# AdaLN-modulated layer: gated recurrent linear attention followed by a token-shift feed-forward

A Trainium2 kernel in raw Bass, and a series of changes to it. Each change is traced through the code, then its result is given.

After a setup phase that prepares weights and modulation vectors, `attend` and then `ffn` walk over `NB` = 32 blocks of `TB` = 256 tokens, with the first two and last two bodies unrolled around a `Fori`. In each phase the tensor engine puts products and transposes into PSUM banks, the scalar and vector engines take them to SBUF, gpsimd adds the residual, and the sync queue loads and stores blocks. In `attend` the scores within a chunk are built in `A` from a diagonal and seven levels of merges, and a state `S` is carried between blocks. The matrix products made by `product` are split into high and low parts, with three matmuls per step. Order between engines comes from semaphores, whose expected counts are computed from the block number.

## The inputs

The reference program's inputs, by name, type and shape:

~~~text
L0_attn_x: float32 [2, 4096, 512]
L0_attn_wq: float32 [512, 512]
L0_attn_wk: float32 [512, 512]
L0_attn_wv: float32 [512, 512]
L0_attn_wo: float32 [512, 512]
L0_attn_wg1: float32 [512, 128]
L0_attn_wg2: float32 [128, 512]
L0_attn_norm_w: float32 [512]
L0_ffn_W_r: float32 [512, 512]
L0_ffn_W_k: float32 [512, 512]
L0_ffn_W_v: float32 [512, 512]
L0_ffn_mu_r: float32 [512]
L0_ffn_mu_k: float32 [512]
L0_c: float32 [2, 512]
L0_wmod: float32 [512, 3072]
~~~

## The kernel

This version passes the check below. Parts that the changes do not touch are left out, as marked.

~~~python
import concourse.bass as bass
from concourse import mybir
from contextlib import ExitStack
F32 = mybir.dt.float32
F32R = mybir.dt.float32r
I32 = mybir.dt.int32
ALU = mybir.AluOpType
ACT = mybir.ActivationFunctionType
P = 128
B, T, E = 2, 4096, 512
H = 4
KT = E // P
TB = 256
NC = TB // P
NB = B * T // TB
BPB = NB // B
G = H * NC
LEVELS = [1, 2, 4, 8, 16, 32, 64]
NL = len(LEVELS) + 1
NM = 8
NU = len(LEVELS)
EPS = 1e-5
FLOOR = 0.25
QSCALE = float(2 * P) ** -0.5
XS = 4
def adaln_kernel(nc, x, wq, wk, wv, wo, wg1, wg2, norm_w, W_r, W_k, W_v, mu_r, mu_k, c, wmod, out):
    xf = x.rearrange("b t e -> (b t) e")
    of = out.rearrange("b t e -> (b t) e")
    x2d = nc.dram_tensor("x2_scratch", (B * T, E), F32, kind="Internal").ap()
    def sb(ctx, name, shape, dt=F32):
        return ctx.enter_context(nc.sbuf_tensor(name, shape, dt))
    def sem(ctx, name):
        return ctx.enter_context(nc.semaphore(name))
    def wait(eng, s, value):
        if not isinstance(value, int) or value > 0:
            eng.wait_ge(s, value)
    with ExitStack() as top:
        bank = [top.enter_context(nc.psum_tensor(f"bank{n}", [P, 512], F32)) for n in range(6)]
        lvl2 = top.enter_context(nc.psum_tensor("lvl2", [P, 1024], F32))
# ... lines 40 to 54 left out
        W = {}
# ... lines 56 to 71 left out
def slot(n):
    return bass.ds(n % XS, 1)
# ... lines 74 to 80 left out
def ln_stats(dve, ln, n, half, par):
    dve.wait_ge(ln["x_in"][par], 16 * (half + 1))
    for ch in range(NC):
        last = dve.bn_stats(ln["st"][:, ch, :], chunk(ln, n, ch))
    last.then_inc(ln["stat"], 1)
def ln_var(dve, ln, n):
    for ch in range(NC):
        last = dve.bn_aggr(ln["mv"][:, ch, :], ln["st"][:, ch, :])
    last.then_inc(ln["var"], 1)
    dve.wait_ge(ln["var"], n + 1)
    dve.tensor_scalar(ln["ve"][:, :], ln["mv"][:, :, 1], EPS, None, ALU.add).then_inc(ln["ve_ready"], 1)
# ... lines 92 to 100 left out
def setup(nc, sb, sem, wait, env):
# ... lines 102 to 104 left out
    GATES = (2, 5)
    COLS = (1, 0, 4, 3)
    ORDER = (1, 0, 2, 5, 4, 3)
    with ExitStack() as ctx:
# ... lines 109 to 136 left out
        with nc.Block() as block:
            @block.sync
            def _(sp):
                sp.dma_start(vrows[0:B * KT, :], c.rearrange("b (k p) -> (b k) p", p=P)).then_inc(small_in, 16)
                vector_load(sp, 1, env["mu_r"])
                for n, v in enumerate(ORDER):
                    if n == 5:
                        sp.wait_ge(mod_ready, 1)
                    sp.dma_start(mod_raw[n][:, :, :], wmod[:, v * E:(v + 1) * E].rearrange("(k p) n -> p k n", p=P)
                                 ).then_inc(mod_in[v], 16)
                    if n == 1:
                        ln_load(sp, ln, env["xf"], 0, 0)
                ln_load(sp, ln, env["xf"], 1, 1)
# ... lines 150 to 212 left out
            def _(dve):
                dve.wait_ge(vec_turned, 1)
                dve.tensor_copy(env["vec"][:, :], bank[5][:, 0:(B + 3) * KT]).then_inc(vec_sb, 1)
                dve.wait_ge(sig_ready, 1)
                dve.tensor_tensor(out=csil[:, :, :].rearrange("p b k -> p (b k)"), in0=cT, in1=csig[:, :], op=ALU.mult).then_inc(silu_ready, 1)
                def low(name, n):
                    dve.wait_ge(hi_done, n)
                    hi, lo = W[name]
                    dve.tensor_tensor(out=lo[:, :, :], in0=raw[name][:, :, :], in1=hi[:, :, :].bitcast(F32), op=ALU.subtract)
                def cols(n):
                    dve.wait_ge(cols_ready, n + 1)
                    half = mcol[:, 2 * n:2 * n + 2, :, :]
                    dve.tensor_copy(half.rearrange("p v k b -> p (v k b)"), lvl2[:, n * 2 * KT * B:(n + 1) * 2 * KT * B]).then_inc(mcopy, 1)
                    dve.wait_ge(mcopy, n + 1)
                    for b in range(B):
# ... lines 228 to 243 left out
                dve.tensor_tensor(out=raw["o"][:, :, :], in0=raw["o"][:, :, :],
                                  in1=mean_sb[:, :, :].to_broadcast([P, KT, E]), op=ALU.subtract).then_inc(wo_centred, 1)
                dve.wait_ge(row_sb, 4)
                for n, v in enumerate(GATES):
# ... lines 248 to 251 left out
                dve.wait_ge(mag, 1)
                dve.tensor_scalar(gmag[:, :, :], gmag[:, :, :], FLOOR, None, ALU.max).then_inc(mag, 1)
                dve.wait_ge(mag, 2)
                dve.scalar_tensor_tensor(out=gmag[:, :, :], in0=gsgn[:, :, :], scalar=-1.0, in1=gmag[:, :, :],
                                         op0=ALU.add, op1=ALU.mult).then_inc(gate_rows, 1)
                for n, name in enumerate(("v", "g1", "g2", "o"), 3):
                    low(name, n)
# ... lines 259 to 262 left out
            def _(pe):
                pe.wait_ge(const_set, 3)
                pe.wait_ge(small_in, 64)
                n = (B + 3) * KT
                pe.transpose(bank[5][:, 0:n], vrows[:, :], ident[0:n, 0:n]).then_inc(vec_turned, 1)
                pe.wait_ge(silu_ready, 1)
                def mod_rows(n):
# ... lines 270 to 274 left out
                def mod_cols(n):
                    pe.wait_ge(row_sb, 2 if n == 0 else 6)
                    wait(pe, mcopy, n)
                    for q in range(2):
# ... lines 279 to 300 left out
def attend(nc, sb, sem, wait, env):
# ... lines 302 to 305 left out
    with ExitStack() as ctx:
# ... lines 307 to 312 left out
        K = [sb(ctx, f"K{n}", [P, G, P]) for n in range(2)]
        f = sb(ctx, "f", [P, G, P])
        V = [sb(ctx, f"V{n}", [P, NC, E]) for n in range(2)]
# ... lines 316 to 319 left out
        A = sb(ctx, "A", [P, G, P])
        Kt = sb(ctx, "Kt", [P, NC, H, P])
        S = [sb(ctx, f"S{n}", [P, H, P]) for n in range(NC)]
# ... lines 323 to 335 left out
        def run(eng, start, body):
            start()
            body(0, 0, True, True, False)
            body(0, 1, True, True, True)
            with eng.Fori(1, NB // 2 - 1) as half:
                body(half, 0, True, True, True)
                body(half, 1, True, True, True)
            body(NB // 2 - 1, 0, True, False, True)
            body(NB // 2 - 1, 1, False, False, True)
        def level_bank(idx):
            return lbank[idx % 2]
        NEAR = [(slice(0, 4), lvl2[:, :].rearrange("p (b c) -> p b c", b=2)[:, :, 0:3 * P]),
                (slice(4, 6), bank[3][:, :].rearrange("p (b c) -> p b c", b=1)[:, :, 0:3 * P]),
                (slice(6, 8), bank[4][:, :].rearrange("p (b c) -> p b c", b=1)[:, :, 0:3 * P])]
        with nc.Block() as block:
            @block.sync
            def _(sp):
                def store(n, par):
                    wait(sp, x2_sb, 2 * (n + 1))
                    sp.dma_start(x2d[rows(n), :].rearrange("(c p) e -> p c e", p=P),
                                 xs[:, slot(n), :].rearrange("p a (c e) -> p (a c) e", c=NC)).then_inc(x_out[par], 16)
                def body(half, par, has_next, has_next2, has_prev):
                    n = 2 * half + par
                    if has_next2:
                        wait(sp, x_out[par], 16 * half)
                        sp.wait_ge(ln["stat"], n + 1)
                        ln_load(sp, ln, xf, n + 2, par)
                    if not has_next:
                        for q in range(2):
                            sp.wait_ge(x_out[q], 16 * (NB // 2 - 1))
                            ln_load(sp, ln2, x2d, q, q)
                    if has_prev:
                        store(n - 1, 1 - par)
                run(sp, lambda: None, body)
                store(NB - 1, (NB - 1) % 2)
            @block.gpsimd
            def _(pool):
                def carry(ticks):
                    wait(pool, ticked, ticks)
                    pool.tensor_tensor(out=tick[:, :], in0=mhalf[:, 0:1], in1=mhalf[:, 0:1], op=ALU.mult).then_inc(ticked, 1)
                def rstd_o(n):
                    pool.wait_ge(ve_o, n + 1)
                    pool.tensor_tensor(out=rso[:, :], in0=veo[:, :], in1=mhalf[:, :], op=ALU.pow).then_inc(rstdo, 1)
                def h_low(n):
                    wait(pool, h_hi, n + 1)
                    pool.tensor_tensor(out=hT[1][:, :, :], in0=hF[:, :, :], in1=hT[0][:, :, :].bitcast(F32),
                                       op=ALU.subtract).then_inc(h_lo, 1)
                def add(n, ch):
                    wait(pool, y_sb, 2 * n + ch + 1)
                    carry(2 * n + ch)
                    dst = xs[:, slot(n), ch * E:(ch + 1) * E].rearrange("p a e -> p (a e)")
                    pool.tensor_tensor(out=dst, in0=dst, in1=y[:, ch, :], op=ALU.add).then_inc(x2_sb, 1)
                def start():
                    h_low(0)
                    ln_rstd(pool, ln, mhalf, 1)
                    h_low(1)
# ... lines 392 to 409 left out
            def _(act):
                def h_affine(n):
                    wait(act, h_lo, n)
                    for k in range(KT):
# ... lines 414 to 416 left out
                        act.activation(hF[:, k, :], src, ACT.Identity, scale=scl[0][:, bass.ds(n, 1), k],
                                       bias=sft[0][:, bass.ds(n, 1), k]).then_inc(h_full, 1)
                def q_gate(n, par, pair):
                    act.wait_ge(mm["q"], 2 * n + pair + 1)
# ... lines 421 to 430 left out
                def g1_high(n):
                    act.wait_ge(mm["g1"], n + 1)
                    act.copy(g1[0][:, :], bank[2][:, 0:TB]).then_inc(g1_hi, 1)
                def gate(n, par, ch):
                    wait(act, sto_s, 2 * (n - 1))
                    act.wait_ge(mm["gate"], 2 * n + ch + 1)
                    act.activation(og[par][:, ch, :], bank[ch][:, :], ACT.Sigmoid).then_inc(gate_sb, 1)
                def start():
                    for n, src in enumerate((env["W_r"], env["W_k"])):
                        act.dma_start(ffn_raw[n][:, :, :], src.rearrange("(k p) n -> p k n", p=P)).then_inc(w_in, 16)
                    h_affine(0)
                    for pair in range(2):
                        q_gate(0, 0, pair)
                    for pair in range(2):
                        k_and_f(0, 0, pair)
                    for ch in range(NC):
                        v_copy(0, 0, ch)
                    g1_high(0)
                    for ch in range(NC):
                        gate(0, 0, ch)
                    h_affine(1)
                def body(half, par, has_next, has_next2, has_prev):
# ... lines 453 to 463 left out
                    act.wait_ge(mm["lvl"], NL * n + 7)
                    act.wait_ge(merged, NM * (n + 1))
                    src = level_bank(6).rearrange("p (g t) -> p g t", g=G)
                    for q in range(2):
# ... lines 468 to 489 left out
            def _(dve):
# ... lines 491 to 493 left out
                def q_silu(n, par, pair):
                    dve.wait_ge(q_sig, 2 * n + pair + 1)
                    dst = Q[par][:, 4 * pair:4 * pair + 4, :]
                    dve.scalar_tensor_tensor(out=dst, in0=bank[2 + pair][:, :].rearrange("p (g t) -> p g t", t=P), scalar=QSCALE, in1=dst,
                                             op0=ALU.mult, op1=ALU.mult).then_inc(q_sb, 1)
                def f_signed(n, par, pair):
                    dve.wait_ge(k_f, 2 * n + pair + 1)
                    dst = f[:, 4 * pair:4 * pair + 4, :].rearrange("p g t -> p (g t)")
                    wait(dve, f_sb, 2 * n + pair)
                    dve.tensor_scalar(eq[:, :], dst, 0.5, 2.0, ALU.is_equal, ALU.mult).then_inc(f_eq, 1)
                    dve.wait_ge(f_eq, 2 * n + pair + 1)
                    dve.scalar_tensor_tensor(out=dst, in0=eq[:, :], scalar=-1.0, in1=dst,
                                             op0=ALU.add, op1=ALU.mult).then_inc(f_sb, 1)
                def q_odd(n, par):
                    dve.wait_ge(f_sb, 2 * (n + 1))
                    dve.wait_ge(q_sb, 2 * (n + 1))
                    dve.tensor_tensor(out=Qo[par], in0=Q[par][:, :, 1::2], in1=f[:, :, 1::2], op=ALU.mult).then_inc(qodd, 1)
                def g1_low(n):
                    dve.wait_ge(g1_hi, n + 1)
                    dve.tensor_tensor(out=g1[1][:, :], in0=bank[2][:, 0:TB], in1=g1[0][:, :].bitcast(F32),
                                      op=ALU.subtract).then_inc(g1_lo, 1)
                def ogt_low(n, ch):
                    dve.wait_ge(ogt_hi, 2 * n + ch + 1)
                    dve.tensor_tensor(out=ogT[1][:, ch, :, :].rearrange("p k t -> p (k t)"), in0=bank[ch][:, :],
                                      in1=ogT[0][:, ch, :, :].rearrange("p k t -> p (k t)").bitcast(F32),
                                      op=ALU.subtract).then_inc(ogt_lo, 1)
                def wo_scale(n, ch, b):
                    dve.wait_ge(mm["wo"], 2 * n + ch + 1)
                    dve.wait_ge(rstdo, n + 1)
                    wait(dve, x2_sb, 2 * (n - 1) + ch + 1)
                    dve.scalar_tensor_tensor(out=y[:, ch, :], in0=bank[3 - 2 * ch][:, :], scalar=rso[:, ch:ch + 1],
                                             in1=gab[:, bass.ds(b, 1), :].rearrange("p a e -> p (a e)"),
                                             op0=ALU.mult, op1=ALU.mult).then_inc(y_sb, 1)
                def tots(par, m):
                    cnt = G * P // m
                    off = G * P - 2 * cnt
                    t = f[:, :, :].rearrange("p g t -> p (g t)") if m == 1 else Tot[:, off:off + cnt]
                    return t.rearrange("p (n two) -> p n two", two=2)
                def level_update(n, par, m, idx, has_next2):
                    nb = G * P // (2 * m)
                    t = tots(par, m)
                    if m == 1:
                        dve.wait_ge(mm["lvl"], NL * n + 2)
                        dve.wait_ge(qodd, n + 1)
                        dve.wait_ge(merged, NM * n + 1)
                        tq, tk = Q[par].rearrange("p g (n two) -> p g n two", two=2), K[par][:, :, 0::2]
                        fe = f[:, :, 0::2]
                        dve.tensor_tensor(out=tq[:, :, :, 1], in0=Qo[par], in1=fe, op=ALU.mult)
                        dve.tensor_tensor(out=tq[:, :, :, 0], in0=tq[:, :, :, 0], in1=fe, op=ALU.mult)
                        dve.tensor_tensor(out=tk, in0=tk, in1=f[:, :, 1::2], op=ALU.mult).then_inc(level, 1)
                        first_merge(0).then_inc(merged, 1)
                        diagonal(1)
                        diagonal(2).then_inc(merged, 1)
                        dve.wait_ge(merged, NM * n + 3)
                        dve.tensor_tensor(out=Tot[:, 0:G * P // 2].rearrange("p (g n) -> p g n", g=G), in0=fe, in1=f[:, :, 1::2], op=ALU.mult)
                        first_merge(1)
                        first_merge(2).then_inc(merged, 1)
                        return
                    cnt2 = G * P // (2 * m)
                    off2 = G * P - 2 * cnt2
                    dve.wait_ge(mm["lvl"], NL * n + idx + 1)
                    dve.wait_ge(level, NU * n + idx - 1)
                    if idx <= 5:
                        dve.wait_ge(merged, NM * n + idx + 2)
                    if m == 64 and has_next2:
                        dve.wait_ge(ln["stat"], n + 3)
                    dve.tensor_tensor(out=Tot[:, off2:off2 + cnt2], in0=t[:, :, 0], in1=t[:, :, 1], op=ALU.mult)
                    q = Q[par].rearrange("p g (n two m) -> p g n two m", two=2, m=m)[:, :, :, 1, :]
                    tq = t[:, :, 0:1].rearrange("p (g n) one -> p g n one", g=G).to_broadcast([P, G, nb // G, m])
                    k = K[par][:, :, :].rearrange("p g t -> p (g t)").rearrange("p (n two m) -> p n two m", two=2, m=m)[:, :, 0, :]
                    dve.tensor_tensor(out=q, in0=q, in1=tq, op=ALU.mult)
                    dve.tensor_tensor(out=k, in0=k, in1=t[:, :, 1:2].to_broadcast([P, nb, m]), op=ALU.mult).then_inc(level, 1)
                def level_merge(n, m, idx):
                    nb = 64 // m
                    dst = A[:, :, :].rearrange("p g (n two m) -> p g n two m", two=2, m=m)[:, :, :, 1, :]
                    src = level_bank(idx).rearrange("p (g n m) -> p g n m", g=G, m=m)
                    msk = masks[:, idx - 1, :].rearrange("p (n m) -> p n m", m=m).unsqueeze(1).to_broadcast([P, G, nb, m])
                    dve.copy_predicated(dst, msk, src).then_inc(merged, 1)
                def diagonal(part):
                    groups, src = NEAR[part]
                    nb = src.shape[1]
                    return dve.tensor_tensor(out=A[:, groups, :].rearrange("p (b g) t -> p b g t", b=nb),
                                             in0=src.rearrange("p b (g t) -> p b g t", g=2)[:, :, :, 0:P],
                                             in1=ident[:, :].unsqueeze(1).unsqueeze(1).to_broadcast([P, nb, 2, P]), op=ALU.mult)
                def first_merge(part):
                    groups, src = NEAR[part]
                    nb = src.shape[1]
                    return dve.copy_predicated(A[:, groups, :].rearrange("p (b g) (n two) -> p b g n two", b=nb, two=2)[:, :, :, :, 1],
                                               masks[:, 0, :].unsqueeze(1).unsqueeze(1).to_broadcast([P, nb, 2, P // 2]),
                                               src.rearrange("p b (g t) -> p b g t", g=2)[:, :, :, P:P + P // 2])
                def gated_var(n):
                    for ch in range(NC):
                        last = dve.bn_aggr(mvo[:, ch, :], sto[:, ch, :])
                    last.then_inc(varo, 1)
                    dve.wait_ge(varo, n + 1)
                    dve.tensor_scalar(veo[:, :], mvo[:, :, 1], EPS, None, ALU.add).then_inc(ve_o, 1)
                def start():
                    dve.memset(S[0][:, :, :], 0.0)
                    dve.memset(lvl2[:, :], 0.0)
                    ln_stats(dve, ln, 1, 0, 1)
                    dve.wait_ge(ln["stat"], 2)
                    ln_var(dve, ln, 1)
                    h_high(0)
                    dve.wait_ge(mm["t1"], 2)
                    ln_apply(dve, ln, 1)
                    for pair in range(2):
                        q_silu(0, 0, pair)
                    for pair in range(2):
                        f_signed(0, 0, pair)
                    q_odd(0, 0)
                    g1_low(0)
                    h_high(1)
                def body(half, par, has_next, has_next2, has_prev):
                    n = 2 * half + par
                    prev_b = (n - 1) // BPB if has_prev else 0
                    dve.wait_ge(mm["lvl"], NL * n + 1)
                    wait(dve, sto_s, 2 * n)
                    wait(dve, mm["o"], 2 * n)
                    wait(dve, merged_act, 2 * n)
                    diagonal(0).then_inc(merged, 1)
                    if has_prev:
                        gated_var(n - 1)
                    for idx, m in enumerate(LEVELS, 1):
                        level_update(n, par, m, idx, has_next2)
                        if m == 1 and has_prev:
                            ogt_low(n - 1, 0)
                            ogt_low(n - 1, 1)
                        if 1 < m <= 16:
                            level_merge(n, m, idx)
                        if has_next and m in (2, 4):
                            q_silu(n + 1, 1 - par, m // 4)
                        if has_next and m in (8, 16):
                            f_signed(n + 1, 1 - par, m // 16)
                        if has_next and m == 16:
                            q_odd(n + 1, 1 - par)
                        if has_next2 and m == 32:
                            ln_stats(dve, ln, n + 2, half + 1, par)
                        if has_next2 and m == 64:
                            ln_var(dve, ln, n + 2)
                    if has_next2:
# ... lines 634 to 639 left out
                    def gated(ch):
                        dve.wait_ge(mm["o"], 2 * n + ch + 1)
                        dve.wait_ge(gate_sb, 2 * n + ch + 1)
                        bk = bank[2]
                        dve.tensor_tensor(out=og[par][:, ch, :], in0=bk[:, :], in1=og[par][:, ch, :], op=ALU.mult).then_inc(og_sb, 1)
                    def gated_stats(ch):
                        dve.wait_ge(og_sb, 2 * n + ch + 1)
                        dve.bn_stats(sto[:, ch, :], og[par][:, ch, :]).then_inc(sto_s, 1)
                    gated(0)
                    dve.wait_ge(mm["ds"], 2 * n + 1)
                    dve.wait_ge(level, NU * (n + 1))
                    wait(dve, s_flag, n)
# ... lines 652 to 655 left out
                    last.then_inc(s_mid, 1)
                    dve.wait_ge(mm["ds"], 2 * n + 2)
                    dve.wait_ge(s_mid, n + 1)
                    for h in range(H):
# ... lines 660 to 662 left out
                    dve.wait_ge(s_new, n + 1)
                    dve.tensor_scalar(S[0][:, :, :], S[0][:, :, :], flags[:, bass.ds(n + 1, 1)], None, ALU.mult).then_inc(s_flag, 1)
                    gated_stats(0)
                    if has_next2:
# ... lines 667 to 684 left out
            def _(pe):
                def product(dst, lhs, rhs, steps):
                    terms = [(a, b, s) for s in range(steps) for a, b in ((0, 0), (0, 1), (1, 0))]
                    for t, (a, b, s) in enumerate(terms):
                        last = pe.matmul(dst, lhs(a, s), rhs(b, s), start=(t == 0), stop=(t == len(terms) - 1))
                    return last
                def t1(n):
                    pe.wait_ge(ln["xn_ready"], n + 1)
                    for k in range(KT):
                        for ch in range(NC):
                            col = (k % 2) * TB + ch * P
                            last = pe.transpose(bank[5 - 5 * (k // 2)][:, col:col + P], xn[:, ch, k * P:(k + 1) * P], ident[:, :])
                        if k % 2:
                            last.then_inc(mm["t1"], 1)
                def rows_of(name, pair, first, key):
                    for o in range(2):
                        h = 2 * pair + o
                        last = product(bank[first + pair][:, o * TB:(o + 1) * TB],
                                       lambda a, s: W[name][a][:, s, h * P:(h + 1) * P], lambda b, s: hT[b][:, s, :], KT)
                    last.then_inc(mm[key], 1)
# ... lines 705 to 707 left out
                def g1_rows():
                    product(bank[2][:, 0:TB], lambda a, s: W["g1"][a][:, s, :], lambda b, s: hT[b][:, s, :], KT).then_inc(mm["g1"], 1)
                def gate_rows(ch):
                    product(bank[ch][:, :], lambda a, s: g1[a][:, ch * P:(ch + 1) * P],
                            lambda b, s: W["g2"][b][:, s, :], 1).then_inc(mm["gate"], 1)
                def t2(n, par, ch):
# ... lines 714 to 716 left out
                    last.then_inc(mm["t2"], 1)
                def wo_rows(n, ch):
                    pe.wait_ge(ogt_lo, 2 * n + ch + 1)
                    product(bank[3 - 2 * ch][:, :], lambda a, s: ogT[a][:, ch, s, :],
                            lambda b, s: W["o"][b][:, s, :], KT).then_inc(mm["wo"], 1)
                def start():
                    t1(0)
                    pe.wait_ge(h_lo, 1)
                    for pair in range(2):
                        rows_of("q", pair, 2, "q")
                    pe.wait_ge(h_full, 4)
                    for pair in range(2):
                        rows_of("k", pair, 4, "k")
                    for ch in range(NC):
                        v_rows(ch)
                    pe.wait_ge(q_sb, 1)
                    g1_rows()
                    pe.wait_ge(g1_lo, 1)
                    pe.wait_ge(v_sb, 2)
                    for ch in range(NC):
                        gate_rows(ch)
                    pe.wait_ge(k_f, 2)
                    pe.wait_ge(gate_sb, 1)
                    t1(1)
                def body(half, par, has_next, has_next2, has_prev):
                    n = 2 * half + par
                    q, k = Q[par], K[par]
                    def level_product(idx):
                        m = LEVELS[idx - 1]
                        pe.wait_ge(level, NU * n + idx - 1)
                        pe.wait_ge(merged, NM * n + (2 if idx <= 3 else idx + 1))
                        dst = level_bank(idx)
                        for g in range(G):
                            if m <= 16:
                                for b in range(2):
                                    part = dst[64 * b:64 * b + 64, g * 64 + 32 * b:g * 64 + 32 * b + 32]
                                    tokens = slice(64 * b, 64 * b + 64)
                                    rhs = q[:, g, tokens].rearrange("p (n two m) -> p n two m", two=2, m=m)[:, :, 1, :]
                                    last = pe.matmul(part.rearrange("p (n m) -> p n m", m=m), k[:, g, tokens], rhs,
                                                     start=True, stop=True)
                            elif m == 32:
                                for b in range(2):
                                    last = pe.matmul(dst[64 * b:64 * b + 32, g * 64 + 32 * b:g * 64 + 32 * b + 32],
                                                     k[:, g, 64 * b:64 * b + 32], q[:, g, 64 * b + 32:64 * b + 64], start=True, stop=True)
                            else:
                                last = pe.matmul(dst[0:64, g * 64:(g + 1) * 64], k[:, g, 0:64], q[:, g, 64:128], start=True, stop=True)
                        last.then_inc(mm["lvl"], 1)
# ... lines 764 to 777 left out
                            pe.wait_ge(h_full, 4 * (n + 2))
                        t2(n - 1, 1 - par, 0)
                        wait(pe, y_sb, 2 * (n - 1))
                        t2(n - 1, 1 - par, 1)
                    if has_next:
                        pe.wait_ge(h_lo, n + 2)
                        wait(pe, og_sb, 2 * n)
                        rows_of("q", 0, 2, "q")
                    level_product(2)
                    if has_next:
                        pe.wait_ge(merged, NM * n + 4)
                        rows_of("q", 1, 2, "q")
                    else:
                        pe.wait_ge(merged, NM * n + 4)
                        wo_rows(n - 1, 0)
                    level_product(3)
                    if has_next:
                        rows_of("k", 0, 4, "k")
                    else:
                        wo_rows(n - 1, 1)
                    level_product(4)
                    if has_next:
                        pe.wait_ge(h_full, 4 * (n + 2))
                        rows_of("k", 1, 4, "k")
                    level_product(5)
                    if has_next:
                        pe.wait_ge(gate_sb, 2 * (n + 1))
                        wait(pe, ogt_lo, 2 * n)
                        v_rows(0)
                    level_product(6)
                    if has_next:
                        v_rows(1)
                    level_product(7)
                    if has_next:
                        pe.wait_ge(q_sb, 2 * (n + 2))
                        g1_rows()
                    if has_prev and has_next:
                        wait(pe, s_mid, n)
                        wo_rows(n - 1, 0)
                    pe.wait_ge(level, NU * (n + 1))
                    if has_next:
                        pe.wait_ge(k_f, 2 * (n + 2))
                    for ch in range(NC):
                        for h in range(H):
                            last = pe.transpose(bank[4 + ch][:, h * P:(h + 1) * P], k[:, h * NC + ch, :], ident[:, :])
                        last.then_inc(mm["kt"], 1)
                    if has_next:
                        pe.wait_ge(g1_lo, n + 2)
                        for ch in range(NC):
# ... lines 827 to 845 left out
                    for ch in range(NC):
                        pe.wait_ge(kt_sb, 2 * n + ch + 1)
                        if ch == 1:
                            pe.wait_ge(kt_sb, 2 * n + 1)
                        for h in range(H):
                            last = pe.matmul(bank[3 + ch][:, h * P:(h + 1) * P], Kt[:, ch, h, :], V[par][:, ch, h * P:(h + 1) * P],
                                             start=True, stop=True)
                        last.then_inc(mm["ds"], 1)
                    if has_next2:
                        pe.wait_ge(kt_sb, 2 * (n + 1))
                        pe.wait_ge(gate_sb, 2 * (n + 1) + 1)
                        t1(n + 2)
                    if has_prev and has_next:
                        pe.wait_ge(gate_sb, 2 * (n + 2))
                        wo_rows(n - 1, 1)
                    pe.wait_ge(s_mid, n + 1)
                    pe.wait_ge(og_sb, 2 * n + 1)
                    output(1)
                run(pe, start, body)
                pe.wait_ge(y_sb, 2 * (NB - 1))
                for ch in range(NC):
                    t2(NB - 1, (NB - 1) % 2, ch)
                for ch in range(NC):
                    pe.wait_ge(s_mid, NB)
                    if ch == 1:
                        pe.wait_ge(ogt_lo, 2 * NB)
                    wo_rows(NB - 1, ch)
def ffn(nc, sb, sem, wait, env):
# ... lines 874 to 878 left out
    KK, TT, RR, FV = bank8[0:2], bank8[2:4], bank8[4:6], bank8[6:8]
    with ExitStack() as ctx:
        W = {n: [sb(ctx, f"f{n}_{part}", [P, KT, E], F32R) for part in ("hi", "lo")] for n in "rkv"}
        raw = {"r": ffn_raw[0], "k": ffn_raw[1], "v": sb(ctx, "v_raw", [P, KT, E])}
        v_in = sem(ctx, "v_in")
        TURNS = [(name, u) for name in "krv" for u in range(KT)]
        TURN_BANK = [bank8[n] for n in (0, 1, 6, 7, 4, 5, 6, 7, 6, 7, 6, 7)]
# ... lines 886 to 904 left out
        def run(eng, start, body):
            start()
            body(0, 0, True, True, False)
            body(0, 1, True, True, True)
            with eng.Fori(1, NB // 2 - 1) as half:
                body(half, 0, True, True, True)
                body(half, 1, True, True, True)
            body(NB // 2 - 1, 0, True, False, True)
            body(NB // 2 - 1, 1, False, False, True)
        with nc.Block() as block:
            @block.sync
            def _(sp):
                def store(n, par):
                    wait(sp, x3, 2 * (n + 1))
                    sp.dma_start(of[rows(n), :].rearrange("(c p) e -> p c e", p=P),
                                 xs[:, slot(n), :].rearrange("p a (c e) -> p (a c) e", c=NC)).then_inc(x_out[par], 16)
                def start():
                    for q in range(2):
                        sp.wait_ge(x2_out[q], 16 * (NB // 2))
                def body(half, par, has_next, has_next2, has_prev):
                    n = 2 * half + par
                    if has_next2:
                        wait(sp, x_out[par], 16 * half)
                        sp.wait_ge(ln["stat"], n + 1)
                        ln_load(sp, ln, x2d, n + 2, par)
                    if has_prev:
                        store(n - 1, 1 - par)
                run(sp, start, body)
                store(NB - 1, (NB - 1) % 2)
                for q in range(2):
                    sp.wait_ge(x_out[q], 16 * (NB // 2))
            @block.gpsimd
            def _(pool):
                def carry(ticks):
                    wait(pool, ticked, ticks)
                    pool.tensor_tensor(out=tick[:, :], in0=mhalf[:, 0:1], in1=mhalf[:, 0:1], op=ALU.mult).then_inc(ticked, 1)
                def start():
                    ln_rstd(pool, ln, mhalf, 1)
                def body(half, par, has_next, has_next2, has_prev):
                    n = 2 * half + par
                    if has_next2:
                        ln_rstd(pool, ln, mhalf, n + 2)
                    for ch in range(NC):
                        pool.wait_ge(r_sig, 2 * n + ch + 1)
                        carry(4 * n + ch)
                        pool.tensor_tensor(out=r[:, ch, :], in0=r[:, ch, :],
                                           in1=gab[:, bass.ds(n // BPB + B, 1), :].rearrange("p a e -> p (a e)"),
                                           op=ALU.mult).then_inc(r_gb, 1)
                    for ch in range(NC):
                        pool.wait_ge(rv, 2 * n + ch + 1)
                        carry(4 * n + 2 + ch)
                        pool.tensor_tensor(out=chunk(ln, n, ch), in0=chunk(ln, n, ch), in1=r[:, ch, :], op=ALU.add).then_inc(x3, 1)
                run(pool, start, body)
            @block.scalar
            def _(act):
                def h_affine(n):
                    wait(act, halo, n + 1)
                    for k in range(KT):
                        if k % 2 == 0:
                            act.wait_ge(mm["t"], 2 * n + k // 2 + 1)
                        last = act.activation(h2[:, k, 1:TB + 1], TT[k // 2][:, (k % 2) * TB:(k % 2 + 1) * TB], ACT.Identity,
                                              scale=scl[1][:, bass.ds(n, 1), k], bias=sft[1][:, bass.ds(n, 1), k])
                    last.then_inc(h_sb, 1)
                def high(n, name):
                    ready, used, part, full, done = ((xk_f, "k", xk, xk32, xk_hi) if name == "k" else
# ... lines 970 to 978 left out
                def start():
                    act.dma_start(raw["v"][:, :, :], env["W_v"].rearrange("(k p) n -> p k n", p=P)).then_inc(v_in, 16)
                    h_affine(0)
                    weights_high(range(0, 4))
                    high(0, "k")
                    weights_high(range(4, 8))
                    high(0, "r")
# ... lines 986 to 1000 left out
                    if not has_prev:
                        weights_high(range(10, 12))
                    for ch in range(NC):
                        act.wait_ge(mm["r"], 2 * n + ch + 1)
                        wait(act, x3, 2 * n)
                        act.activation(r[:, ch, :], RR[ch][:, :], ACT.Sigmoid).then_inc(r_sig, 1)
                    if has_next:
                        high(n + 1, "k")
                        high(n + 1, "r")
                run(act, start, body)
            @block.vector
            def _(dve):
                def shift(n, name):
                    if name == "k":
                        dve.wait_ge(h_sb, n + 1)
                        dve.tensor_tensor(out=dd[:, :, :], in0=h2[:, :, 1:TB + 1], in1=h2[:, :, 0:TB], op=ALU.subtract).then_inc(diff, 1)
                        dve.wait_ge(diff, n + 1)
                    dst, mu, s = (xk32, muk, xk_f) if name == "k" else (xr32, mur, xr_f)
                    for k in range(KT):
                        last = dve.scalar_tensor_tensor(out=dst[:, k, :], in0=dd[:, k, :], scalar=mu[:, k:k + 1],
                                                        in1=h2[:, k, 0:TB], op0=ALU.mult, op1=ALU.add)
                    last.then_inc(s, 1)
                    if name == "r":
                        dve.wait_ge(xr_f, n + 1)
                        dve.tensor_scalar(h2[:, :, 0:1], h2[:, :, TB:TB + 1], flags[:, bass.ds(n + 1, 1)], None,
                                          ALU.mult).then_inc(halo, 1)
                def low(n, name):
                    part, full, hi_s, lo_s = (xk, xk32, xk_hi, xk_lo) if name == "k" else (xr, xr32, xr_hi, xr_lo)
                    dve.wait_ge(hi_s, n + 1)
                    dve.tensor_tensor(out=part[1][:, :, :], in0=full[:, :, :], in1=part[0][:, :, :].bitcast(F32),
                                      op=ALU.subtract).then_inc(lo_s, 1)
                def weights_low(turns):
                    for t in turns:
                        name, u = TURNS[t]
                        hi, lo = W[name]
                        dve.wait_ge(wt_hi, t + 1)
                        dve.tensor_tensor(out=lo[:, u, :], in0=TURN_BANK[t][:, :], in1=hi[:, u, :].bitcast(F32),
                                          op=ALU.subtract).then_inc(wt_lo, 1)
                def start():
                    dve.memset(h2[:, :, 0:1], 0.0).then_inc(halo, 1)
                    shift(0, "k")
                    weights_low(range(0, 4))
                    low(0, "k")
                    shift(0, "r")
                    weights_low(range(4, 8))
                    low(0, "r")
                    ln_stats(dve, ln, 1, 0, 1)
                    dve.wait_ge(ln["stat"], 2)
                    ln_var(dve, ln, 1)
                    dve.wait_ge(mm["t"], 2)
                    ln_apply(dve, ln, 1)
                def body(half, par, has_next, has_next2, has_prev):
                    n = 2 * half + par
                    for pair in range(2):
                        part = rl[:, 2 * pair:2 * pair + 2, :]
                        dve.wait_ge(relu, 2 * n + pair + 1)
                        dve.tensor_tensor(out=part, in0=part, in1=part, op=ALU.mult).then_inc(sq, 1)
                    if not has_prev:
                        weights_low(range(8, 10))
                    for pair in range(2):
                        part = rl[:, 2 * pair:2 * pair + 2, :]
                        dve.wait_ge(ka_hi, 2 * n + pair + 1)
                        dve.tensor_tensor(out=ka[1][:, 2 * pair:2 * pair + 2, :], in0=part,
                                          in1=ka[0][:, 2 * pair:2 * pair + 2, :].bitcast(F32), op=ALU.subtract).then_inc(ka_lo, 1)
                    if not has_prev:
                        weights_low(range(10, 12))
                    if has_next2:
                        ln_stats(dve, ln, n + 2, half + 1, par)
                    if has_next:
                        if has_next2:
                            dve.wait_ge(ln["stat"], n + 3)
                        shift(n + 1, "k")
                        shift(n + 1, "r")
                        if has_next2:
                            ln_var(dve, ln, n + 2)
                        low(n + 1, "k")
                        low(n + 1, "r")
                    if has_next2:
                        dve.wait_ge(mm["t"], 2 * (n + 2))
                        ln_apply(dve, ln, n + 2)
                    for ch in range(NC):
                        dve.wait_ge(mm["v"], 2 * n + ch + 1)
                        dve.wait_ge(r_gb, 2 * n + ch + 1)
                        dve.tensor_tensor(out=r[:, ch, :], in0=FV[ch][:, :], in1=r[:, ch, :], op=ALU.mult).then_inc(rv, 1)
                run(dve, start, body)
            @block.tensor
            def _(pe):
                def product(dst, lhs, rhs, steps):
                    terms = [(a, b, s) for s in range(steps) for a, b in ((0, 0), (0, 1), (1, 0))]
                    for t, (a, b, s) in enumerate(terms):
                        last = pe.matmul(dst, lhs(a, s), rhs(b, s), start=(t == 0), stop=(t == len(terms) - 1))
                    return last
                def transposes(n):
                    pe.wait_ge(ln["xn_ready"], n + 1)
                    wait(pe, h_sb, n)
                    for k in range(KT):
                        for ch in range(NC):
# ... lines 1098 to 1109 left out
                def start():
                    transposes(0)
                    pe.wait_ge(w_in, 32)
                    turn(range(0, 8))
                    pe.wait_ge(wt_lo, 4)
# ... lines 1115 to 1144 left out
_INS = ['L0_attn_x', 'L0_attn_wq', 'L0_attn_wk', 'L0_attn_wv', 'L0_attn_wo', 'L0_attn_wg1', 'L0_attn_wg2', 'L0_attn_norm_w',
        'L0_ffn_W_r', 'L0_ffn_W_k', 'L0_ffn_W_v', 'L0_ffn_mu_r', 'L0_ffn_mu_k', 'L0_c', 'L0_wmod']
def kernel(**inputs):
# ... lines 1148 to 1153 left out
    for name in _INS:
        a = _np.ascontiguousarray(inputs[name])
        arrays[f"in_{name}"] = a
        args.append(nc.dram_tensor(f"in_{name}", a.shape, _mybir.dt.from_np(a.dtype), kind="ExternalInput").ap())
    args.append(nc.dram_tensor("out_0", (B, T, E), _mybir.dt.float32, kind="ExternalOutput").ap())
# ... lines 1159 to 1162 left out
~~~

## The check

Each version is built for the chip and then run in the instruction-level simulator with its race detector on. The run must end, and the outputs must be finite and agree with the reference within bounds. A version can fail by a data race (a PSUM bank conflict among them), a semaphore race, a deadlock, NaN or inf, wrong values, a read of memory that it has not written, or a refusal by the build. The simulator fills memory that was never written with NaN and refuses most reads of bytes that still belong to an earlier tile.

## Change 1, to the kernel above

This one passes the check and is taken as given; some later changes start from it.

~~~diff
--- before.py
+++ after.py
@@ -787,14 +787,9 @@
                     if has_next:
                         pe.wait_ge(merged, NM * n + 4)
                         rows_of("q", 1, 2, "q")
-                    else:
-                        pe.wait_ge(merged, NM * n + 4)
-                        wo_rows(n - 1, 0)
                     level_product(3)
                     if has_next:
                         rows_of("k", 0, 4, "k")
-                    else:
-                        wo_rows(n - 1, 1)
                     level_product(4)
                     if has_next:
                         pe.wait_ge(h_full, 4 * (n + 2))
@@ -811,7 +806,7 @@
                     if has_next:
                         pe.wait_ge(q_sb, 2 * (n + 2))
                         g1_rows()
-                    if has_prev and has_next:
+                    if has_prev:
                         wait(pe, s_mid, n)
                         wo_rows(n - 1, 0)
                     pe.wait_ge(level, NU * (n + 1))
@@ -855,8 +850,9 @@
                         pe.wait_ge(kt_sb, 2 * (n + 1))
                         pe.wait_ge(gate_sb, 2 * (n + 1) + 1)
                         t1(n + 2)
-                    if has_prev and has_next:
-                        pe.wait_ge(gate_sb, 2 * (n + 2))
+                    if has_prev:
+                        if has_next:
+                            pe.wait_ge(gate_sb, 2 * (n + 2))
                         wo_rows(n - 1, 1)
                     pe.wait_ge(s_mid, n + 1)
                     pe.wait_ge(og_sb, 2 * n + 1)
~~~

## Change 2, to the kernel above

~~~diff
--- before.py
+++ after.py
@@ -1010,20 +1010,19 @@
                 run(act, start, body)
             @block.vector
             def _(dve):
-                def shift(n, name):
-                    if name == "k":
-                        dve.wait_ge(h_sb, n + 1)
-                        dve.tensor_tensor(out=dd[:, :, :], in0=h2[:, :, 1:TB + 1], in1=h2[:, :, 0:TB], op=ALU.subtract).then_inc(diff, 1)
-                        dve.wait_ge(diff, n + 1)
-                    dst, mu, s = (xk32, muk, xk_f) if name == "k" else (xr32, mur, xr_f)
-                    for k in range(KT):
-                        last = dve.scalar_tensor_tensor(out=dst[:, k, :], in0=dd[:, k, :], scalar=mu[:, k:k + 1],
-                                                        in1=h2[:, k, 0:TB], op0=ALU.mult, op1=ALU.add)
-                    last.then_inc(s, 1)
-                    if name == "r":
-                        dve.wait_ge(xr_f, n + 1)
-                        dve.tensor_scalar(h2[:, :, 0:1], h2[:, :, TB:TB + 1], flags[:, bass.ds(n + 1, 1)], None,
-                                          ALU.mult).then_inc(halo, 1)
+                def shift(n):
+                    dve.wait_ge(h_sb, n + 1)
+                    prev = h2[:, :, 0:TB]
+                    dve.tensor_tensor(out=dd[:, :, :], in0=h2[:, :, 1:TB + 1], in1=prev, op=ALU.subtract).then_inc(diff, 1)
+                    dve.wait_ge(diff, n + 1)
+                    for dst, mu, s in ((xk32, muk, xk_f), (xr32, mur, xr_f)):
+                        for k in range(KT):
+                            last = dve.scalar_tensor_tensor(out=dst[:, k, :], in0=dd[:, k, :], scalar=mu[:, k:k + 1],
+                                                            in1=h2[:, k, 0:TB], op0=ALU.mult, op1=ALU.add)
+                        last.then_inc(s, 1)
+                    dve.wait_ge(xr_f, n + 1)
+                    dve.tensor_scalar(h2[:, :, 0:1], h2[:, :, TB:TB + 1], flags[:, bass.ds(n + 1, 1)], None,
+                                      ALU.mult).then_inc(halo, 1)
                 def low(n, name):
                     part, full, hi_s, lo_s = (xk, xk32, xk_hi, xk_lo) if name == "k" else (xr, xr32, xr_hi, xr_lo)
                     dve.wait_ge(hi_s, n + 1)
@@ -1038,10 +1037,9 @@
                                           op=ALU.subtract).then_inc(wt_lo, 1)
                 def start():
                     dve.memset(h2[:, :, 0:1], 0.0).then_inc(halo, 1)
-                    shift(0, "k")
+                    shift(0)
                     weights_low(range(0, 4))
                     low(0, "k")
-                    shift(0, "r")
                     weights_low(range(4, 8))
                     low(0, "r")
                     ln_stats(dve, ln, 1, 0, 1)
@@ -1069,8 +1067,7 @@
                     if has_next:
                         if has_next2:
                             dve.wait_ge(ln["stat"], n + 3)
-                        shift(n + 1, "k")
-                        shift(n + 1, "r")
+                        shift(n + 1)
                         if has_next2:
                             ln_var(dve, ln, n + 2)
                         low(n + 1, "k")
~~~

The two calls of `shift` per block become one that computes `xk32`, then `xr32`, then the halo column, so that in `start` all three precede `weights_low(range(0, 4))`. Two things are to be checked: whether column 0 of `h2` is overwritten only after every `xk32` and `xr32` read of it, and whether the new order in `start` leaves each wait among the vector, scalar and tensor engines satisfiable.

`shift(n)` reads column 0 of `h2` in nine instructions: the `dd` subtraction, four for `xk32` and four for `xr32`, each with `in1=h2[:, k, 0:TB]`. The ninth raises `xr_f`, and `dve.wait_ge(xr_f, n + 1)` stands before the `tensor_scalar` that writes column 0. The Trainium skill's PSUM page states that VectorE's queue is strict FIFO and that an increment attached to an engine instruction fires on its completion, so the nine reads precede the write. That write takes `halo` to n + 2, the count for which `h_affine(n + 1)` waits before it refills columns 1 to `TB`.

In `body` the emitted sequence is unchanged. In `start` the only wait of `shift(0)` on another engine is `h_sb` at 1. It comes from `h_affine(0)`, which stands on the scalar queue before any `weights_high` and needs `halo` at 1, raised by the memset, and `transposes(0)`, the tensor engine's first call. `diff` and `xr_f` are raised by the vector engine itself. The `weights_low` and `low` calls keep their mutual order, so `wt_lo` reaches 4 as needed, `xk_f` rises where it did before, and `xr_f` rises sooner.

Verdict: it passes the check.

Result: the version passed the check.

## Change 3, on top of change 1

~~~diff
--- before.py
+++ after.py
@@ -850,9 +850,8 @@
                         pe.wait_ge(kt_sb, 2 * (n + 1))
                         pe.wait_ge(gate_sb, 2 * (n + 1) + 1)
                         t1(n + 2)
-                    if has_prev:
-                        if has_next:
-                            pe.wait_ge(gate_sb, 2 * (n + 2))
+                    if has_prev and has_next:
+                        pe.wait_ge(gate_sb, 2 * (n + 2))
                         wo_rows(n - 1, 1)
                     pe.wait_ge(s_mid, n + 1)
                     pe.wait_ge(og_sb, 2 * n + 1)
~~~

The call `wo_rows(n - 1, 1)` after the `mm["ds"]` products goes back under `has_prev and has_next`, together with its `gate_sb` wait. Two things are to be checked: whether `mm["wo"]` reaches every count that `wo_scale` waits for, through the last block and the tail, and whether `bank[1]` holds the product of the right block and chunk each time `wo_scale` reads it.

`NB` is 32, so the last body has n = 31 with `has_next` False. Each `wo_rows` call raises `mm["wo"]` by one. The chunk 0 call runs in blocks 1 to 31, which gives 31 increments; the chunk 1 call now runs in blocks 1 to 30, which gives 30. The tensor engine leaves the loop with `mm["wo"]` at 61.

`wo_scale` for block 30, chunk 1 waits for 2 * 30 + 1 + 1 = 62, and only after that wait does it raise `y_sb`, which therefore stands at 61. In the tail, `pe.wait_ge(y_sb, 2 * (NB - 1))` needs 62 and stands before both `t2` calls and the last two `wo_rows` calls, the only ones left to raise `mm["wo"]`. The vector engine waits for the tensor engine, and the tensor engine for the vector engine. Gpsimd's `add(30, 1)` also waits for `y_sb` at 62, so `x2_sb` stays at 61 and `store(30, ...)` cannot start.

For chunk 1, `bank[3 - 2 * ch]` is `bank[1]`, and block 30's product is never issued into it. That is a second fault: the 62nd increment would belong to block 31's product in `bank[3]`. The circle closes before that product is issued.

Verdict: it deadlocks.

Result: the version deadlocked.

~~~text
DeadlockException: Deadlock detected!
simulate(): machine quiescent with 7 timeline(s) still parked — deadlock:
  Core 0: DVE waits for PE, PE waits for DVE.
  The program has branches, so an instruction said to be still to come may never run.
  Core 0: DVE is stuck at I-1838 (EventSemaphore, just before kernel.py:524): mm_wo (Sem160) is 61 and must be >= 62. PE I-4073 (Matmult, kernel.py:689) would add 1, but comes 21 instructions after I-4050, where PE is stuck; 1 more instruction would add to it.
  Core 0: PE is stuck at I-4050 (EventSemaphore, just before kernel.py:716): y_sb (Sem185) is 61 and must be >= 62. DVE I-1839 (TensorScalarPtr, kernel.py:524) would add 1, but comes 1 instruction after I-1838, where DVE is stuck; 2 more instructions would add to it.
[cut]
~~~

## Change 4, on top of change 1

~~~diff
--- before.py
+++ after.py
@@ -589,7 +589,6 @@
                     dve.tensor_scalar(veo[:, :], mvo[:, :, 1], EPS, None, ALU.add).then_inc(ve_o, 1)
                 def start():
                     dve.memset(S[0][:, :, :], 0.0)
-                    dve.memset(lvl2[:, :], 0.0)
                     ln_stats(dve, ln, 1, 0, 1)
                     dve.wait_ge(ln["stat"], 2)
                     ln_var(dve, ln, 1)
@@ -610,7 +609,8 @@
                     wait(dve, sto_s, 2 * n)
                     wait(dve, mm["o"], 2 * n)
                     wait(dve, merged_act, 2 * n)
-                    diagonal(0).then_inc(merged, 1)
+                    dve.tensor_tensor(out=A[:, :, :], in0=lvl2[:, :].rearrange("p (g t) -> p g t", g=G),
+                                      in1=ident[:, :].unsqueeze(1).to_broadcast([P, G, P]), op=ALU.mult).then_inc(merged, 1)
                     if has_prev:
                         gated_var(n - 1)
                     for idx, m in enumerate(LEVELS, 1):
~~~

The memset of `lvl2` in `start` is removed, and `diagonal(0)` gives way to one multiply of all of `lvl2`, seen as `G` groups of `P` columns, by `ident` into all of `A`. Two things are to be checked: whether every element of `lvl2` that is read has been written by then, and whether the columns read for each group are those where the tensor engine puts its product.

`NEAR[0]` lays out `lvl2` as two banks of 512 columns and uses `[:, :, 0:3 * P]` of each, so the near products own columns 0 to 383 and 512 to 895. Columns 384 to 511 and 896 to 1023 lie outside that layout, and `dve.memset(lvl2[:, :], 0.0)`, which wrote all 1024 columns before block 0, is removed; the printed lines of `setup` use `lvl2` only in `cols`, in slices of 16 columns from column 0. The later level products come too late: `level_product` waits for `merged` at 2 or more in block 0, and the new multiply makes the first increment. That multiply reads all 8 * 128 = 1024 columns, so in block 0 it takes in columns without a value, and the simulator refuses the read.

The columns are wrong as well. `diagonal` takes group 2b + g from column 512b + 192g, so groups 0 to 3 start at 0, 192, 512 and 704. The new view starts them at 0, 128, 256 and 384. `diagonal(1)` and `diagonal(2)` rewrite groups 4 to 7, but groups 1 to 3 keep wrong diagonals, group 3 from the unwritten columns, so a chip would compute wrong values too. The refused read is met first, since it happens before any output is compared.

Verdict: it reads memory that it has not written, or goes out of bounds.

Result: the version read memory that it had not written, or went out of bounds.

~~~text
RuntimeError: Attempt to read data for psum tensor lvl2 (id: 7) accessed memory that's partially uninitialized
~~~
